# A change to a kernel

A Trainium2 kernel in raw Bass. Each change is traced through the code before it is run; then its result is given, and at the end why.

## The inputs

From the reference program:

~~~python
kernel_name = 'mk_seq_postln_d1_jaxref_r4_87d275'
~~~

The reference program's inputs, by name, type and shape:

~~~text
L0_attn_u: float32 [2, 2048, 512]
L0_attn_W_in: float32 [2184, 512]
L0_attn_conv_w: float32 [1152, 4]
L0_attn_conv_b: float32 [1152]
L0_attn_dt_bias: float32 [8]
L0_attn_A_log: float32 [8]
L0_attn_D: float32 [8]
L0_attn_norm_w: float32 [1024]
L0_attn_W_out: float32 [512, 1024]
L0_ffn_W_up: float32 [2048, 512]
L0_ffn_W_gate: float32 [2048, 512]
L0_ffn_W_down: float32 [512, 2048]
~~~

## The kernel

This version passes the check below. Parts that the changes do not touch are left out, as marked.

~~~python
from contextlib import ExitStack
import concourse.bass as bass
from concourse import mybir
F32 = mybir.dt.float32
F16 = mybir.dt.float16
ALU = mybir.AluOpType
ACT = mybir.ActivationFunctionType
AX = mybir.AxisListType
P = 128
D = 512
NB = 8
T = 512
C = T // P
H = 8
N = 64
NP = H // 2
KD = D // P
QC = H + 1
KF = 16
# ... lines 20 to 22 left out
FW = KF * D
# ... lines 24 to 31 left out
EPS = 1e-5
# ... lines 33 to 48 left out
def is_at(t, value):
    return isinstance(t, int) and t == value
# ... lines 51 to 91 left out
NQ = KF // 2
X_AT = {2: (0,), 3: (1, 2), 4: (3,), 5: (4, 5), 6: (6,)}
X_AT_FIRST = {4: (0,), 5: (1, 2), 6: (3, 4), 7: (5, 6)}
def build(nc, a, out):
    with ExitStack() as ctx:
        def sb(name, shape, dt=F32):
            return ctx.enter_context(nc.sbuf_tensor(name, shape, dt))
        def sem(name):
            return ctx.enter_context(nc.semaphore(name))
# ... lines 101 to 105 left out
        x1_dram = nc.dram_tensor("x1_dram", [NB, C, P, D], F32, kind="Internal").ap()
# ... lines 107 to 111 left out
        tanh_scale, hid_scale, out_scale = (sb(x, [P, 1]) for x in ("tanh_scale", "hid_scale", "out_scale"))
# ... lines 113 to 116 left out
        w_out = sb("w_out", [P, 2, H, D], F16)
# ... lines 118 to 134 left out
        u_tok = rows[:, 0:2 * D].rearrange("p (b d) -> p b d", b=2)
        res = rows[:, 2 * D:4 * D].rearrange("p (b d) -> p b d", b=2)
# ... lines 137 to 183 left out
        p_y = [bank(f"p_y{q}") for q in range(2)]
# ... lines 185 to 261 left out
        def factor(f, w, k, q):
# ... lines 263 to 265 left out
            elif q < 6:
                home = tail_u[:, (q - 4) * 7 + i, :]
            elif q == 6:
# ... lines 269 to 271 left out
            return home[:, (2 * w + k) * P:(2 * w + k + 1) * P]
        def halves(v):
            return v.rearrange("p (h e) -> p h e", h=2)
        def kb(v, k, n=1):
            return v[:, k * 512:(k + n) * 512]
        acc16, thz16, c16, st16, btok16, sq16, turn16, tri16 = (
            v.bitcast(F16) for v in (acc[:, :, :].rearrange("p b e -> p (b e)"), thz[:, :, :].rearrange("p b e -> p (b e)"),
                                     c_ch[:, :, :].rearrange("p b e -> p (b e)"), st[:, :, :].rearrange("p c e -> p (c e)"),
                                     b_tok[:, :, :, :].rearrange("p b c e -> p (b c e)"), sq_sum[:, :], u_raw[:, 1024:2048],
                                     tri_ones[:, :, :].rearrange("p b e -> p (b e)")))
        XS_AT = [[(kb(b, k), kb(b, k + 1)) for b, k in
               ((xs_more[:, :], 0), (xs_more[:, :], 2), (c16, 0), (turn16, 0), (turn16, 2), (btok16, 0), (acc16, 4))],
              [(kb(b, k), kb(b, k + 1)) for b, k in
               ((acc16, 0), (acc16, 2), (thz16, 0), (thz16, 2), (c16, 2), (sq16, 0))]
              + [(kb(st16, 0), kb(tri16, 0))]]
        xs_hi, xs_lo = ([[halves(XS_AT[b][j][k]) for j in range(7)] for b in range(2)] for k in range(2))
        x_f = quant[:, 0:2048].rearrange("p (k h e) -> p k h e", k=KD, h=2)
        x_first = [v[:, 0, :].bitcast(F32).rearrange("p (k h e) -> p k h e", k=2, h=2) for v in (u_hi, u_lo)]
        def quarters(upper, lower):
            at = {"B11": upper[:, :, 0, :], "B12": upper[:, :, 1, :], "B21": lower[:, :, 0, :], "B22": lower[:, :, 1, :]}
            at.update({"T1": at["B11"], "T2": at["B11"], "T3": at["B12"], "T4": at["B21"]})
            return at
        place_first, place_later = quarters(*x_first), quarters(x_f[:, 0:2, :, :], x_f[:, 2:4, :, :])
        def place(n, x):
            return (place_first if is_at(n, 0) else place_later)[x]
        cum_g_flat, grow_flat = (v[:, :, :, :].rearrange("p b c e -> p (b c e)") for v in (cum_g, grow))
        s1, u2, u3 = cum_g_flat[:, 0:512], cum_g_flat[:, 512:1024], grow_flat[:, 0:512]
        th = halves(u3)
        rest_x = [quant[:, 2048:2560], grow_flat[:, 512:1024]]
        c_a = [v[:, :, :, :].rearrange("p b c e -> p (b c e)").rearrange("p (w h e) -> p w h e", w=2, h=2) for v in (c_dec, b_dec)]
        c_b = xdt[:, :, :, :].rearrange("p b c e -> p (b c e)").rearrange("p (w h e) -> p w h e", w=2, h=2)
        flat3 = [(v[:, :, :].rearrange("p b e -> p (b e)")).bitcast(F16) for v in (x_ch, z_ch, y_ch, yg, sq)]
        flat4 = [(v[:, :, :, :].rearrange("p b c e -> p (b c e)")).bitcast(F16) for v in (seg, carry, cb_mask)]
        wout16 = w_out[:, :, :, :].rearrange("p s h e -> p (s h e)")
        raw16 = raw[:, :, :].rearrange("p b e -> p (b e)").bitcast(F16)
        PAIRS = [[kb(b, k, 4) for b, k in ((flat4[0], 0), (flat4[1], 0), (flat4[2], 0), (flat3[0], 0), (flat3[0], 4), (flat3[1], 0),
                                           (flat3[1], 4), (flat3[2], 0))],
                 [kb(b, k, 4) for b, k in ((flat3[3], 0), (flat3[4], 0), (wout16, 0), (wout16, 4), (wout16, 8), (wout16, 12),
                                           (raw16, 0), (raw16, 4))]]
        def hidden_tile(par, m, low):
            return kb(PAIRS[par][m % NQ], m // NQ + 2 * low)
        down_raw = raw16[:, 8 * 512:16 * 512].rearrange("p (m d) -> p m d", d=D)
# ... lines 314 to 320 stand in the diff
        p_down, p_x = [ring[1], ring[2]], ring[0]
        def p_chain(n, q):
            return ring[0] if is_at(n, 0) and q == 0 else (p_st, p_seg)[q % 2]
        p_prod = {2: p_y[0], 4: p_y[1], 5: p_turn, 3: p_turn}
        tern_in = [sem(f"tern_in{q}") for q in range(NQ + 1)]
        xin_in = sem("xin_in")
        xres_in = [sem(f"xres_in{k}") for k in range(2)]
        y_out = sem("y_out")
        scales_ok = sem("scales_ok")
        ssq_full = sem("ssq_full")
        ms_ok = sem("ms_ok")
        px_full = sem("px_full")
        xf_ok = sem("xf_ok")
        xt_ok = sem("xt_ok")
        xhi_ok = sem("xhi_ok")
        xlo_ok = sem("xlo_ok")
        prod = {k: sem(f"prod{k}_full") for k in range(1, 8)}
        s1_ok = sem("s1_ok")
        u2_ok = sem("u2_ok")
        u3_ok = sem("u3_ok")
        c11_ok = sem("c11_ok")
        c12_ok = sem("c12_ok")
        c21_ok = sem("c21_ok")
        c22_ok = sem("c22_ok")
        tanh_ok = sem("tanh_ok")
        act_ok = sem("act_ok")
        hid_ok = sem("hid_ok")
# ... lines 348 to 353 stand in the diff
        var_f_ok = sem("ffn_var_ok")
        rstd_f_ok = sem("ffn_rstd_ok")
        yn_ok = sem("ffn_y_ok")
        def raw_piece(m):
            home = (raw[:, 0, :], raw[:, 1, :], quant[:, 0:2048], rows[:, :], raw[:, 1, :], raw[:, 0, :])[m]
            return home[:, 0:KD * PIECES[m][1]].rearrange("p (k e) -> p k e", k=KD)
        def quantised(n):
            return not (is_at(n, 0) or is_at(n, 1) or is_at(n, NB))
        def quant_row(n, par, p):
            if isinstance(n, int):
                return 2, (n - (NB - 2)) * 4 + p
            return (0, n * 2 + (p - 2 * (Q0 + 1))) if par else (1, n * 2 + (p - 2 * Q0))
        def abs_slot(n, p):
            k = n * 4 + p - 1 if is_at(n, 0) or is_at(n, 1) else -1
            return 4 * k if 0 <= k < N_ABS // 4 else None
        def more(n):
            return not (is_at(n, NB) or is_at(n, NB - 1))
        def state_slot(n, p):
            return not (is_at(n, 0) and p == 0) and not (is_at(n, NB) and p > 0)
        def gate_slot(n, p):
            return not (is_at(n, 0) and p < 2) and not (is_at(n, NB) and p > 1)
        def run_steps(eng, step):
            step(0, 0)
            step(1, 1)
            with eng.Fori(0, QN // 2) as i:
                step(i * 2 + Q0, 0)
                step(i * 2 + (Q0 + 1), 1)
            step(NB - 2, 0)
            step(NB - 1, 1)
        def ffn_steps(eng, step):
            step(-1, 1)
            step(0, 0)
            step(1, 1)
            with eng.Fori(0, (NB - 4) // 2) as i:
                step(i * 2 + 2, 0)
                step(i * 2 + 3, 1)
            step(NB - 2, 0)
            step(NB - 1, 1)
        def has_up(t):
            return not is_at(t, NB - 1)
        def has_down(t):
# ... lines 395 to 397 left out
        def pair_at(t, par, q, back):
            if q < back:
                return (t, par, q - back + NQ) if has_down(t) else None
            return (t + 1, 1 - par, q - back) if has_up(t) else None
        def rest(t, q):
            if is_at(t, NB - 1) and q:
                return (t, q // 2) if q % 2 else None
            if not has_down(t) or q % 2 or (is_at(t, 0) and q == 0):
                return None
            return (t, q // 2 - 1) if q else (t - 1, C - 1)
# ... lines 408 to 416 left out
        def _(sp):
# ... lines 418 to 553 left out
            def load_x(n, k):
# ... lines 555 to 558 left out
                sp.dma_start(u_raw[:, 0:1024].rearrange("p (c d) -> p c d", c=C),
                             x1_dram[n].rearrange("c p d -> p c d")[:, :, k * D // 2:(k + 1) * D // 2]).then_inc(xin_in, 16)
            def load_res(n, c):
                wait_apart(sp, y_out, n * 64 + 16 * (c - 1), passed["sp"])
                sp.dma_start(rest_x[c % 2], x1_dram[n, c]).then_inc(xres_in[c % 2], 16)
            def store(n, c):
                wait_apart(sp, yn_ok, n * C + (c + 1), passed["sp"])
                sp.dma_start(out[n, c], rest_x[c % 2]).then_inc(y_out, 16)
# ... lines 567 to 592 left out
            for k, dst in enumerate((down_raw, down_rows)):
                sp.dma_start(dst.rearrange("p m d -> p (m d)").rearrange("p (n q) -> p n q", n=NB // 2),
                             tern_down[k * NB // 2:(k + 1) * NB // 2].rearrange("n p q -> p n q")).then_inc(tern_in[NQ], 16)
# ... lines 596 to 617 left out
        def _(pe):
            def dt_proj(n, par, use):
# ... lines 620 to 623 left out
                for c in range(C):
                    i = 0
                    for us, ws in ((u_hi, 0), (u_lo, 0), (u_hi, 1)):
                        for k in range(KD):
                            mm = pe.matmul(p_turn[:, c * H:(c + 1) * H], us[:, par, k * T + c * P:k * T + (c + 1) * P],
                                           w_in[:, ws, k, COL_DT:COL_DT + H], start=(i == 0), stop=(i == 3 * KD - 1))
                            i += 1
                mm.then_inc(turn_full, 1)
# ... lines 632 to 641 left out
            def ring_room(n, kind, k):
# ... lines 643 to 648 left out
                elif what == "z":
                    pe.wait_ge(z_ok, m * H + (j + 1))
                elif what == "chunk":
# ... lines 652 to 654 left out
            def tile(bank_k, col, par, full):
                i = 0
                for k in range(KD):
                    for us, ws in ((u_hi, 0), (u_lo, 0), (u_hi, 1)):
                        mm = pe.matmul(bank_k[:, :], w_in[:, ws, k, col:col + P], us[:, par, k * T:(k + 1) * T],
                                       start=(i == 0), stop=(i == 3 * KD - 1))
                        i += 1
                mm.then_inc(full, 1)
# ... lines 663 to 670 left out
            def chunk_out(n, c):
# ... lines 672 to 677 left out
                for h in range(H):
                    for ys, ws in ((y_hi, 0), (y_hi, 1), (y_lo, 0)):
                        mm = pe.matmul(ring[b][:, :], ys[:, h, c * P:(c + 1) * P], w_out[:, ws, h, :],
                                       start=(h == 0 and ys is y_hi and ws == 0),
                                       stop=(h == H - 1 and ys is y_lo))
                mm.then_inc(chunk_full, 1)
            def turn_b(n, use):
                wait_apart(pe, bc_ok, n * 3 + 3, passed["pe"])
                wait_apart(pe, turn_free, use, passed["pe"])
                for c in range(C):
                    mm = pe.transpose(p_turn[:, c * N:(c + 1) * N], b_ch[:, c * P:(c + 1) * P], ident[0:N, 0:N])
                mm.then_inc(turn_full, 1)
            def cb(n, par, use):
                pe.wait_ge(turn_free, use)
                for c in range(C):
                    mm = pe.matmul(p_turn[:, c * P:(c + 1) * P], b_ch[:, c * P:(c + 1) * P],
                                   c_ch[0:N, par, c * P:(c + 1) * P], start=True, stop=True)
                mm.then_inc(turn_full, 1)
            def turn_x(n, p, q):
                pe.wait_ge(x_ok, n * H + (2 * p - 1 + q))
                pe.wait_ge(turn_free, turn_use(n, f"x{p}{q}"))
                for c in range(C):
                    mm = pe.transpose(p_turn[:, c * P:(c + 1) * P], x_ch[:, (2 * p - 2 + q) % 4, c * P:(c + 1) * P], ident[:, :])
                mm.then_inc(turn_full, 1)
            def states(n, p):
# ... lines 703 to 705 left out
                for c in range(C):
                    for q in range(2):
                        mm = pe.matmul(p_st[q * N:(q + 1) * N, c * P:(c + 1) * P],
                                       b_dec[:, (p - 1) % 2, c, q * N:(q + 1) * N], xdt[:, q, c, :], start=True, stop=True)
                mm.then_inc(st_full, 1)
            def outputs(n, par, p):
                wait(pe, y_ok, n * H + (2 * p - 2))
                for q in range(2):
                    pe.wait_ge(m_ok, n * H + (2 * p - 1 + q))
                    for c in range(C):
                        pe.matmul(p_y[q][:, c * P:(c + 1) * P], xdt[:, q, c, :], seg[:, q, c, :], start=(c == 0), stop=False, skip_group_check=True)
# ... lines 717 to 719 left out
                for c in range(C):
                    for q in range(2):
                        at = slice(q * N, (q + 1) * N)
                        state = st[at, c - 1, :] if c else carry[at, owner, (p - 1) % 4, :]
                        mm = pe.matmul(p_y[q][:, c * P:(c + 1) * P], state, c_dec[at, (p - 1) % 2, c, :],
                                       start=False, stop=True, skip_group_check=True)
                mm.then_inc(y_full, 1)
            def sum_squares(n, use):
                pe.wait_ge(sqsum_ok, n * (H - 1) + (H - 1))
                pe.wait_ge(turn_free, use)
                for c in range(C):
                    mm = pe.matmul(p_turn[:, c:c + 1], sq_sum[:, c * P:(c + 1) * P], tri_ones[:, 1, 0:1], start=True, stop=True)
                mm.then_inc(turn_full, 1)
# ... lines 733 to 737 left out
            def turn_first(k):
# ... lines 739 to 741 left out
                for c in range(C):
                    mm = pe.transpose(p_turn[:, c * P:(c + 1) * P], u_raw[:, c * D + k * P:c * D + (k + 1) * P], ident[:, :])
                mm.then_inc(turn_full, 1)
            dt_proj(0, 0, 0)
            tile(p_y[0], COL_CB, 0, cbt_full)
# ... lines 747 to 798 left out
                        head_tile(n, par, "z", 2 * p + 1)
                    if p == 1 and not first:
                        sum_squares(n - 1, turn_use(n, "ssq"))
                        chunk_out(n - 1, 0)
                    if p == 1 and more(n):
                        dt_proj(n + 1, 1 - par, turn_use(n, "dt"))
                        cb_tile(n + 1, 1 - par)
                    if p == 1 and not first:
                        for c in range(1, C):
                            chunk_out(n - 1, c)
            run_steps(pe, step)
            def turn(n, k):
                if k % 2 == 0:
                    pe.wait_ge(xin_in, n * 32 + 8 * k)
                wait(pe, xf_ok, n * KD + (k - KD))
                for c in range(C):
                    at = c * (D // 2) + k % 2 * P
                    mm = pe.transpose(p_x[:, c * P:(c + 1) * P], u_raw[:, at:at + P], ident[:, :])
                mm.then_inc(px_full, 1)
            def product(n, par, q, j, first):
                weight, x = FACTORS[j]
                i = SPLIT.index(x)
                bank_j = p_chain(n, q) if j in (1, 6, 7) else p_prod[j]
                for w in range(2):
                    for k in range(2):
                        for xs in (xs_hi, xs_lo):
                            mm = pe.matmul(bank_j[:, w * 256:(w + 1) * 256], factor(weight, w, k, q), xs[par][i][:, k, :],
                                           start=(first and w == 0 and k == 0 and xs is xs_hi), stop=(k == 1 and xs is xs_lo),
                                           skip_group_check=True)
                mm.then_inc(prod[j], 1)
            def down(n, par, c, e):
                if c == 0:
                    pe.wait_ge(hlo_ok, n * KF + (4 * e + 4))
                if e == 0:
                    if is_at(n, 0) and c == 0:
                        pe.wait_ge(tern_in[NQ], 32)
                        pe.wait_ge(chunk_ok, NB * C)
                    wait(pe, res_ok, n * C + (c - 1))
                for m in (2 * e, 2 * e + NQ, 2 * e + 1, 2 * e + 1 + NQ):
                    for low in range(2):
                        mm = pe.matmul(p_down[c % 2][:, :], hidden_tile(par, m, low)[:, c * P:(c + 1) * P], t_down(m),
                                       start=(e == 0 and m == 0 and not low), stop=(m == KF - 1 and low == 1),
# ... lines 841 to 846 stand in the diff
                for c in range(C):
                    mm = pe.matmul(p_x[:, c:c + 1], sq_sum[:, c * P:(c + 1) * P], tri_ones[:, 1, 0:1], start=True, stop=True)
                mm.then_inc(ssq_full, 1)
            def last_chunk(c, half):
                if half == 0 and c < 2:
                    pe.wait_ge((x_ok, z_ok)[c], NB * H)
                    if c == 0:
                        pe.wait_ge(ylo_ok, NB * H - H // 2)
                if half == 0 and c >= 2:
                    pe.wait_ge(chunk_ok, (NB - 1) * C + (c - 1))
                if half == 1 and c == 0:
                    pe.wait_ge(ylo_ok, NB * H)
                for h in range(4 * half, 4 * half + 4):
                    for ys, ws in ((y_hi, 0), (y_hi, 1), (y_lo, 0)):
                        mm = pe.matmul(p_down[c % 2][:, :], ys[:, h, c * P:(c + 1) * P], w_out[:, ws, h, :],
                                       start=(h == 0 and ys is y_hi and ws == 0),
                                       stop=(h == H - 1 and ys is y_lo))
                if half:
                    mm.then_inc(chunk_full, 1)
            turn_x(NB, 0, 0)
            last_chunk(0, 0)
            turn_x(NB, 0, 1)
            last_chunk(1, 0)
            states(NB, 0)
            pe.wait_ge(tern_in[0], 16)
            pe.wait_ge(xlo_ok, 7)
            product(0, 0, 0, 1, True)
            pe.wait_ge(s1_ok, 1)
            product(0, 0, 0, 6, False)
            pe.wait_ge(turn_free, turn_use(NB, "x01") + 1)
            product(0, 0, 0, 5, True)
            outputs(NB, 0, 0)
            pe.wait_ge(u2_ok, 1)
            product(0, 0, 0, 7, False)
            pe.wait_ge(y_ok, NB * H - 1)
            product(0, 0, 0, 2, True)
            pe.wait_ge(y_ok, NB * H)
# ... lines 884 to 889 stand in the diff
                    c, e = q // 2, q % 2 * 2
                    first, second = {1: (None, (0, 1)), 2: (None, (1, 1)), 3: ((2, 0), (2, 1)),
                                     4: ((3, 0), (3, 1))}.get(q, (None, None)) if is_at(t, -1) else (None, None)
                    if has_up(t):
                        if is_at(n, 0):
                            pe.wait_ge(tern_in[q], 48 if q == 7 else 16)
                            if q == 2:
                                pe.wait_ge(st_ok, NB * 16 - 1)
                            if q == 1:
                                pe.wait_ge(m_ok, NB * H)
                        if q == 0:
                            pe.wait_ge(xlo_ok, n * 7 + 1)
                        wait(pe, u3_ok, i - 1)
                        product(n, own, q, 1, True)
                        if has_down(t):
                            down(t, par, c, e)
                        elif q == 2:
                            last_squares()
                        elif first:
                            last_chunk(*first)
                        if q == 0:
                            pe.wait_ge(xlo_ok, n * 7 + 2)
                        wait(pe, c11_ok, i)
                        product(n, own, q, 2, True)
                    if before:
                        m, its, k = before
                        pe.wait_ge(c22_ok, m * NQ + (k + 1))
                        product(m, its, k, 3, False)
                    if has_up(t):
                        if q == 0:
                            pe.wait_ge(xlo_ok, n * 7 + 6)
                        pe.wait_ge(s1_ok, i + 1)
                        product(n, own, q, 6, False)
                        if q == 0:
# ... lines 924 to 931 stand in the diff
                            pe.wait_ge(ms_ok, 1)
                        turn(t + 2, 2 * turned)
                    if has_down(t):
                        down(t, par, c, e + 1)
                    elif second:
                        last_chunk(*second)
                    if has_up(t):
                        wait(pe, c12_ok, i)
                        product(n, own, q, 5, True)
                        pe.wait_ge(u2_ok, i + 1)
                        product(n, own, q, 7, False)
                    if turned is not None:
                        turn(t + 2, 2 * turned + 1)
            ffn_steps(pe, ffn_step)
        @block.scalar
        def _(act):
            def w_hi(m):
                act.wait_ge(raw_in[m], 16)
                c0, w = PIECES[m]
                act.activation(w_in[:, 0, :, c0:c0 + w], raw_piece(m), ACT.Copy, scale=SW).then_inc(w_hi_ok, 1)
            def wout_hi(k):
                for j in range(4):
                    act.wait_ge(wout_mul_ok, 4 * k + j + 1)
                    act.activation(w_out[:, 0, 4 * k + j, :], rows[:, j * D:(j + 1) * D], ACT.Copy).then_inc(wout_hi_ok, 1)
            def magnitude(i):
                act.wait_ge(abs_in[i % 2], 16 * (i // 2 + 1))
                act.activation(quant[:, i % 2 * 2 * QW:(i % 2 + 1) * 2 * QW], quant[:, i % 2 * 2 * QW:(i % 2 + 1) * 2 * QW], ACT.Abs,
                               accum_out=abs_sum[:, i // NB, i % NB:i % NB + 1]).then_inc(abs_ok[0], 1)
            def split_u(n, par):
                act.wait_ge(u_in, n * 16 + 16)
                if not is_at(n, 0):
                    wait(act, z_full, n * H - H)
                act.activation(u_hi[:, par, :], u_raw[:, :], ACT.Copy, scale=SU).then_inc(u_hi_ok, 1)
            def conv_in(n, h):
                act.wait_ge(x_full, n * H + (h + 1))
                wait(act, x_ok, n * H + (h - 1))
                act.activation(acc[:, h % 2, :], ring[ring_bank("x", h)][:, :], ACT.Identity, bias=tap_bias[:, h:h + 1],
                               scale=taps[:, h, 3:4]).then_inc(acc_ok, 1)
            def conv_tanh(n, h):
                act.wait_ge(tap_ok, n * H * 4 + (h * 4 + 4))
                act.activation(ring[ring_bank("x", h)][:, :], acc[:, h % 2, :], ACT.Tanh, scale=1.0 / XS).then_inc(th_ok, 1)
# ... lines 973 to 1053 left out
            def x_high(n, par, j):
# ... lines 1055 to 1077 left out
                if j == 0:
                    wait(act, prod[3], n * NQ - NQ)
# ... lines 1080 to 1088 left out
            cb_in(0, p_y[0])
# ... lines 1090 to 1092 left out
            cb_tanh(0, p_y[0])
# ... lines 1094 to 1173 left out
            def chain_read(n, q, dst, full, ok, free):
                i = n * NQ + q
# ... lines 1176 to 1178 left out
            def hidden_tanh(n, q, second):
                i = n * NQ + q
                act.wait_ge(c21_ok if second else c12_ok, i + 1)
                act.wait_ge(c22_ok if second else c11_ok, i + 1)
# ... lines 1183 to 1185 left out
            def hidden_high(n, par, q, second):
                i = n * NQ + q
                act.wait_ge(hid_ok, 2 * i + (1 if second else 2))
                if q == 0 and second:
                    wait(act, down_full, n * C - C)
                hid = c_b[:, 1, :, :] if second else c_a[q % 2][:, 1, :, :]
                act.activation(halves(hidden_tile(par, q + (NQ if second else 0), 0)), hid, ACT.Copy,
# ... lines 1193 to 1199 left out
            chain_read(0, 0, s1, prod[1], s1_ok, c11_ok)
# ... lines 1201 to 1206 left out
            def ffn_step(t, par):
                n, own = t + 1, 1 - par
                for q in range(1 if is_at(t, -1) else 0, NQ):
                    before, earlier = pair_at(t, par, q, 1), pair_at(t, par, q, 2)
                    if before:
                        m, its, k = before
                        wait(act, act_ok, 2 * (m * NQ + k))
                        chain_read(m, k, u3, prod[7], u3_ok, c21_ok)
# ... lines 1215 to 1218 left out
                    if has_up(t):
                        chain_read(n, q, s1, prod[1], s1_ok, c11_ok)
# ... lines 1221 to 1233 left out
        def _(pool):
# ... lines 1235 to 1275 left out
            def add_squares(n, p, q):
# ... lines 1277 to 1281 left out
                pool.tensor_tensor(sq_sum[:, :], sq_sum[:, :], sq[:, q, :], ALU.add).then_inc(sqsum_ok, 1)
            def corrections(n, par):
                pool.wait_ge(halo_ok, n * QC - QC)
                own = corr[:, par, :, :]
                pool.tensor_tensor(own, halo[:, par, :, :], taps[:, :, 0:1].broadcast_to([P, QC, 3]),
# ... lines 1287 to 1292 left out
                pool.tensor_tensor(corr[:, par, :, 0:2], corr[:, par, :, 0:2], corr_t[:, :, 0:2], ALU.add).then_inc(corr_step, 1)
                pool.wait_ge(corr_step, n * 4 - 4)
                pool.tensor_tensor(corr[:, par, :, 0:1], corr[:, par, :, 0:1], corr_t[:, :, 2:3], ALU.add).then_inc(corr_ok, 1)
            def factor_sums(n, p):
                at = n * 16 + 4 * (p - 4 * Q0)
                wait_apart(pool, tern_ok, n * 4 + (p + 1 - 4 * Q0), passed["pool"])
                pool.tensor_tensor(factors[:, 6, :], factors[:, 0, :], factors[:, 3, :], ALU.add).then_inc(factor_step, 1)
# ... lines 1300 to 1304 left out
            def wout_scale(k):
# ... lines 1306 to 1308 left out
                for j in range(4):
                    h = 4 * k + j
                    pool.tensor_tensor(rows[:, j * D:(j + 1) * D], rows[:, j * D:(j + 1) * D],
                                       norm_s[:, h:h + 1].broadcast_to([P, D]), ALU.mult).then_inc(wout_mul_ok, 1)
            def wout_low(k):
                for j in range(4):
                    h = 4 * k + j
                    pool.wait_ge(wout_hi_ok, h + 1)
                    ins = pool.tensor_tensor(w_out[:, 1, h, :], rows[:, j * D:(j + 1) * D], w_out[:, 0, h, :], ALU.subtract)
# ... lines 1318 to 1349 left out
            def hidden(n, q, second):
                i = n * NQ + q
# ... lines 1352 to 1362 left out
            def ffn_root(n, c):
                pool.wait_ge(var_f_ok, n * C + (c + 1))
                pool.tensor_tensor(rstd_f[:, :], var_f[:, :], exponent[:, 0:1], ALU.pow).then_inc(rstd_f_ok, 1)
# ... lines 1366 to 1376 left out
            def ffn_step(t, par):
                for q in range(1 if is_at(t, -1) else 0, NQ):
                    before = pair_at(t, par, q, 1)
                    done = rest(t, q - 1) if q else None
                    if done and not is_at(t, NB - 1):
                        ffn_root(*done)
# ... lines 1383 to 1394 left out
                    if is_at(t, NB - 1) and rest(t, q):
                        ffn_root(*rest(t, q))
            ffn_steps(pool, ffn_step)
        @block.vector
        def _(dve):
# ... lines 1400 to 1404 left out
            def magnitude(i):
                dve.wait_ge(abs_in[i % 2], 16 * (i // 2 + 1))
                dve.tensor_reduce(abs_sum[:, i // NB, i % NB:i % NB + 1], quant[:, i % 2 * 2 * QW:(i % 2 + 1) * 2 * QW], AX.X,
                                  ALU.add, apply_absolute_value=True).then_inc(abs_ok[1], 1)
# ... lines 1409 to 1412 left out
            def conv(n, par, h):
                own = ring[ring_bank("x", h)]
# ... lines 1415 to 1419 left out
                dve.tensor_tensor(acc[:, buf, 0:3], acc[:, buf, 0:3], corr[:, par, h, :], ALU.add).then_inc(tap_ok, 1)
                dve.tensor_copy(halo[:, par, h, :], own[:, T - 3:T]).then_inc(halo_ok, 1)
                for k in range(3):
                    dve.wait_ge(tap_ok, base + (k + 1))
                    dve.scalar_tensor_tensor(acc[:, buf, k + 1:T], own[:, 0:T - 1 - k], taps[:, h, 2 - k:3 - k],
                                             acc[:, buf, k + 1:T], ALU.mult, ALU.add).then_inc(tap_ok, 1)
            def silu(n, h):
                dve.wait_ge(th_ok, n * H + (h + 1))
                dve.scalar_tensor_tensor(x_ch[:, h % 4, :], ring[ring_bank("x", h)][:, :], 1.0, acc[:, h % 2, :], ALU.add,
                                         ALU.mult).then_inc(x_ok, 1)
            def cb_conv(n, par, b):
# ... lines 1431 to 1433 left out
                dve.tensor_tensor(acc[:, 2, 0:3], acc[:, 2, 0:3], corr[:, par, H, :], ALU.add).then_inc(tapc_ok, 1)
                dve.tensor_copy(halo[:, par, H, :], b[:, T - 3:T]).then_inc(halo_ok, 1)
                for k in range(3):
                    dve.wait_ge(tapc_ok, n * 4 + (k + 1))
                    dve.scalar_tensor_tensor(acc[:, 2, k + 1:T], b[:, 0:T - 1 - k], taps[:, H, 2 - k:3 - k],
                                             acc[:, 2, k + 1:T], ALU.mult, ALU.add).then_inc(tapc_ok, 1)
            def cb_silu(n, par, b):
# ... lines 1441 to 1443 left out
                for half in range(2):
                    dve.scalar_tensor_tensor(c_ch[half * N:(half + 1) * N, par, :], b[0:N, :], 1.0, acc[0:N, 2, :],
                                             ALU.add, ALU.mult).then_inc(bc_ok, 1)
                dve.scalar_tensor_tensor(b_ch[:, :], b[N:P, :], 1.0, acc[N:P, 2, :], ALU.add,
                                         ALU.mult).then_inc(bc_ok, 1)
            def z_gate(n, h):
                dve.wait_ge(thz_ok, n * H + (h + 1))
                wait(dve, yg_ok, n * H + (h - 3))
                dve.scalar_tensor_tensor(z_ch[:, h % 4, :], thz[:, h % 2, :], 1.0, ring[ring_bank("z", h % H)][:, :], ALU.add,
                                         ALU.mult).then_inc(z_ok, 1)
            def dt_first(n, use):
                dve.wait_ge(turn_full, use + 1)
                dve.scalar_tensor_tensor(dt_x[:, :, :], p_turn[:, 0:C * H].rearrange("p (c h) -> p c h", c=C), INV,
                                         dt_bias[:, :].unsqueeze(1).broadcast_to([P, C, H]), ALU.mult,
                                         ALU.add).then_inc(turn_free, 1)
# ... lines 1459 to 1461 left out
            def dt_second(n):
                base = n * DT_V
                dve.wait_ge(dt_a, n * 2 + 1)
                dve.tensor_scalar(dt_w[:, :, :], dt_e[:, :, :], 1.0, 1.0 + ULP, ALU.add, ALU.max).then_inc(dt_v, 1)
                dve.wait_ge(dt_v, base + 2)
                dve.tensor_scalar(dt_m[:, :, :], dt_w[:, :, :], -1.0, None, ALU.add).then_inc(dt_v, 1)
                dve.wait_ge(dt_v, base + 3)
                dve.reciprocal(dt_r[:, :, :], dt_m[:, :, :]).then_inc(dt_v, 1)
            def dt_third(n, par):
# ... lines 1471 to 1477 left out
                dve.scalar_tensor_tensor(dts[:, par, :, :], dt_x[:, :, :], 0.0, dt_s[:, :, :], ALU.max,
                                         ALU.add).then_inc(dt_v, 1)
# ... lines 1480 to 1506 left out
            def state_update(n, par, p, c):
# ... lines 1508 to 1516 left out
                dve.scalar_tensor_tensor(after, before, grow[:, k, c, P - 1:P], p_st[:, c * P:(c + 1) * P],
                                         ALU.mult, ALU.add).then_inc(st_ok, 1)
            def skip(n, p, q):
# ... lines 1520 to 1523 left out
                dve.scalar_tensor_tensor(y_ch[:, q, :], x_ch[:, k % 4, :], d_skip[:, h:h + 1], p_y[q][:, :],
                                         ALU.mult, ALU.add).then_inc(y_ok, 1)
            def mean_square(n, use):
                k = (SY * SW) ** 2
                dve.wait_ge(turn_full, use + 1)
                dve.tensor_scalar(ms[:, :], p_turn[:, 0:C], k / (H * P), k * EPS, ALU.mult, ALU.add).then_inc(turn_free, 1)
            def residual(n, c, bank_c):
# ... lines 1531 to 1535 left out
                dve.scalar_tensor_tensor(res[:, c % 2, :], bank_c[:, :], rms[:, c:c + 1],
                                         u_tok[:, c % 2, :], ALU.mult, ALU.add).then_inc(chunk_ok, 1)
                dve.wait_ge(chunk_ok, n * C + (c + 1))
                dve.bn_stats(stats[:, c % 2, :], res[:, c % 2, :]).then_inc(stat_ok, 1)
                wait_apart(dve, stat_ok, n * C + (c + 1), passed["dve"])
                dve.bn_aggr(mv[:, c % 2, :], stats[:, c % 2, :]).then_inc(mv_ok, 1)
                dve.wait_ge(mv_ok, n * C + (c + 1))
                dve.tensor_scalar(var_e[:, c % 2:c % 2 + 1], mv[:, c % 2, 1:2], EPS, None, ALU.add).then_inc(var_ok, 1)
# ... lines 1544 to 1555 left out
            def mean_magnitude():
                for k in range(2):
                    dve.wait_ge(abs_ok[k], N_ABS // 2)
                dve.tensor_reduce(abs_col[:, :], abs_sum[:, :, :], AX.X, ALU.add).then_inc(abs_col_ok, 1)
            def ffn_scales():
                dve.wait_ge(abs_full, 1)
                dve.tensor_scalar(ffn_scale[:, :], p_st[:, 0:3], 1.0 / (FW * P), EPS_Q, ALU.mult, ALU.add).then_inc(scale_ok, 1)
# ... lines 1563 to 1583 left out
            for q, k in ((slice(0, H), 0.5 * XS), (slice(H, QC), 0.5)):
# ... lines 1585 to 1594 left out
            cb_conv(0, 0, p_y[0])
# ... lines 1596 to 1600 left out
            cb_silu(0, 0, p_y[0])
# ... lines 1602 to 1700 left out
                    if p == 1 and not first:
                        normalise(n - 1, 0)
                        residual(n - 1, 1, ring[ring_bank("chunk", 1)])
                    if p == 1 and more(n):
                        cb_silu(n + 1, 1 - par, ring[ring_bank("cb", 0)])
                        dt_second(n + 1)
                    if p == 1 and not first:
                        normalise(n - 1, 1)
                        residual(n - 1, 2, ring[ring_bank("chunk", 2)])
                        normalise(n - 1, 2)
                        residual(n - 1, 3, ring[ring_bank("chunk", 3)])
                        normalise(n - 1, 3)
            run_steps(dve, step)
            def summed(n, q, c, kept, kept_ok, j, op):
                i = n * NQ + q
                dve.wait_ge(prod[3] if c == "c12" else prod[j], i + 1)
                dve.wait_ge(kept_ok, i + 1)
                half = int(c[2]) - 1
                if c[1] == "1":
                    dst = c_a[q % 2][:, :, half, :]
                    wait(dve, hlo_ok, 2 * i - 2)
                else:
                    dst = c_b[:, :, half, :]
                    wait(dve, hlo_ok, 2 * i - 1)
                dve.tensor_tensor(dst, kept.rearrange("p (w e) -> p w e", w=2),
                                  p_prod[j][:, :].rearrange("p (w e) -> p w e", w=2), op).then_inc(
                                      {"c11": c11_ok, "c12": c12_ok, "c21": c21_ok, "c22": c22_ok}[c], 1)
            def hidden(n, q, second):
                i = n * NQ + q
                dve.wait_ge(tanh_ok, 2 * i + (1 if second else 2))
                up = c_b[:, 0, :, :] if second else c_a[q % 2][:, 0, :, :]
                dve.scalar_tensor_tensor(up, th, 1.0, up, ALU.add, ALU.mult).then_inc(act_ok, 1)
            def hidden_low(n, par, q, second):
                i = n * NQ + q
                m = q + (NQ if second else 0)
                dve.wait_ge(hhi_ok, 2 * i + (1 if second else 2))
                hid = c_b[:, 1, :, :] if second else c_a[q % 2][:, 1, :, :]
                dve.scalar_tensor_tensor(halves(hidden_tile(par, m, 1)), hid, hid_scale[:, 0:1],
                                         halves(hidden_tile(par, m, 0)), ALU.mult, ALU.subtract).then_inc(hlo_ok, 1)
            def ffn_residual(n, c):
                own = rest_x[c % 2]
# ... lines 1742 to 1752 stand in the diff
                dve.tensor_scalar(rest_x[c % 2], rest_x[c % 2], mv_f[:, 0:1], rstd_f[:, :], ALU.subtract, ALU.mult).then_inc(yn_ok, 1)
            skip(NB, 0, 0)
            skip(NB, 0, 1)
            state_update(NB - 1, 1, 3, C - 1)
            z_gate(NB, -1)
            x_low(0, 0, 5)
            within(NB, 0, 0, 0)
            x_low(0, 0, 6)
            for c in range(C - 1):
                state_update(NB, 0, 0, c)
            within(NB, 0, 0, 1)
            dve.tensor_scalar(tanh_scale[:, :], ffn_scale[:, 0:1], 0.5 / SX, None, ALU.mult).then_inc(scales_ok, 1)
            dve.tensor_scalar(hid_scale[:, :], ffn_scale[:, 0:1], 0.5 / SX / SX, None, ALU.mult).then_inc(scales_ok, 1)
            dve.tensor_tensor(out_scale[:, :], ffn_scale[:, 1:2], ffn_scale[:, 2:3], ALU.mult).then_inc(scales_ok, 1)
            dve.wait_ge(scales_ok, 3)
            skip(NB, 1, 0)
            skip(NB, 1, 1)
            summed(0, 0, "c11", s1, s1_ok, 2, ALU.add)
            def ffn_step(t, par):
# ... lines 1772 to 1777 stand in the diff
                        summed(m, k, "c21", u3, u3_ok, 4, ALU.subtract)
                    if earlier:
                        hidden_low(*earlier, False)
                    if is_at(t, -1) and q == 2:
                        k_ = (SY * SW) ** 2
                        dve.wait_ge(ssq_full, 1)
                        dve.tensor_scalar(ms[:, :], p_x[:, 0:C], k_ / (H * P), k_ * EPS, ALU.mult, ALU.add).then_inc(ms_ok, 1)
                    if has_up(t):
                        summed(n, q, "c11", s1, s1_ok, 2, ALU.add)
                    if before:
                        summed(m, k, "c12", u2, u2_ok, 5, ALU.add)
# ... lines 1789 to 1802 stand in the diff
                if is_at(t, NB - 1):
                    ffn_normalise(t, C - 1)
            ffn_steps(dve, ffn_step)
def kernel(L0_attn_u, L0_attn_W_in, L0_attn_conv_w, L0_attn_conv_b, L0_attn_dt_bias, L0_attn_A_log, L0_attn_D,
           L0_attn_norm_w, L0_attn_W_out, L0_ffn_W_up, L0_ffn_W_gate, L0_ffn_W_down):
    import numpy as np
    import concourse.bacc as bacc
    from concourse.bass_utils import run_bass_kernel_spmd
    nseq = 2
    u = np.asarray(L0_attn_u)
    u_blk = u.reshape(nseq, NB // nseq, C, P, D).transpose(1, 0, 2, 3, 4).reshape(NB, C, P, D)
    w = np.asarray(L0_attn_W_in)
    inner = H * P
    z, x, b, c, dt = w[:inner], w[inner:2 * inner], w[2 * inner:2 * inner + N], w[2 * inner + N:2 * inner + 2 * N], w[2 * inner + 2 * N:]
    xz = np.stack([x.reshape(H, P, D), z.reshape(H, P, D)], axis=1).reshape(2 * inner, D)
    w_in = np.concatenate([xz, c, b, dt], axis=0)
    def conv_rows(v):
        v = np.asarray(v).reshape(inner + 2 * N, -1)
        v = np.concatenate([v[:inner], v[inner + N:], v[inner:inner + N]], axis=0)
        return v.reshape(QC, P, -1).transpose(1, 0, 2)
    def tiles(v):
        return v.reshape(-1, P, v.shape[1]).transpose(1, 0, 2).reshape(P, -1)
    ffn = np.stack([tiles(np.asarray(v).T) for v in (L0_ffn_W_up, L0_ffn_W_gate, L0_ffn_W_down)])
    arrays = {
        "u_t": u_blk.reshape(NB, T, KD, P).transpose(0, 3, 2, 1).reshape(NB, P, KD * T),
        "u_tok": u_blk,
        "w_in": w_in.T.reshape(KD, P, WCOL).transpose(1, 0, 2),
        "w_out": tiles(np.asarray(L0_attn_W_out).T),
        "w_ffn": ffn.reshape(3, P, NB, 2 * QW).transpose(0, 2, 1, 3),
        "conv_w": conv_rows(L0_attn_conv_w),
        "conv_b": conv_rows(L0_attn_conv_b)[:, :, 0],
        "norm_w": np.asarray(L0_attn_norm_w).reshape(H, P).T,
        "dt_bias": np.asarray(L0_attn_dt_bias),
        "a_log": np.asarray(L0_attn_A_log),
        "d_skip": np.asarray(L0_attn_D),
    }
    arrays = {f"in_{k}": np.ascontiguousarray(v) for k, v in arrays.items()}
    nc = bacc.Bacc("TRN2", target_bir_lowering=False, num_devices=1)
    a = {k[3:]: nc.dram_tensor(k, v.shape, mybir.dt.from_np(v.dtype), kind="ExternalInput").ap() for k, v in arrays.items()}
    out = nc.dram_tensor("out", (NB, C, P, D), F32, kind="ExternalOutput").ap()
    build(nc, a, out)
    r = run_bass_kernel_spmd(nc, [arrays], core_ids=[0])
    got = np.asarray(r.results[0]["out"])
    return np.ascontiguousarray(got.reshape(NB // nseq, nseq, T, D).transpose(1, 0, 2, 3).reshape(nseq, NB // nseq * T, D))
~~~

## The check

Each version is built for the chip and then run in the instruction-level simulator with its race detector on. The run must end, and the outputs must be finite and agree with the reference within bounds. A version can fail by a data race, a semaphore race, a deadlock, NaN or inf, wrong values, a read of memory that it has not written, or a refusal by the build. The simulator fills memory that was never written with NaN and refuses most reads of bytes that still belong to an earlier tile.

## Change 1, to the kernel above

~~~diff
--- before.py
+++ after.py
@@ -314,7 +314,7 @@
         down_rows = rows[:, :].bitcast(F16).rearrange("p (m d) -> p m d", d=D)
         def t_down(m):
             return down_raw[:, m, :] if m < NQ else down_rows[:, m - NQ, :]
-        stats_f = sb("ffn_stats", [P, 6])
+        stats_f = sb("ffn_stats", [P, 2, 6])
         mv_f = sb("ffn_mv", [P, 2])
         var_f = sb("ffn_var_e", [P, 1])
         rstd_f = sb("ffn_rstd", [P, 1])
@@ -348,6 +348,7 @@
         hhi_ok = sem("hhi_ok")
         hlo_ok = sem("hlo_ok")
         down_full = sem("down_full")
+        down_half = sem("down_half")
         res_ok = sem("ffn_res_ok")
         stat_f_ok = sem("ffn_stat_ok")
         mv_f_ok = sem("ffn_mv_ok")
@@ -841,6 +842,16 @@
                                        skip_group_check=True)
                 if e == 3:
                     mm.then_inc(down_full, 1)
+            def last_down(par, c):
+                pe.wait_ge(res_ok, NB * C - C + c - 1)
+                for half in range(2):
+                    cols = slice(half * D // 2, (half + 1) * D // 2)
+                    for m in range(KF):
+                        for low in range(2):
+                            mm = pe.matmul(p_down[c % 2][:, cols], hidden_tile(par, m, low)[:, c * P:(c + 1) * P],
+                                           t_down(m)[:, cols], start=(half == 0 and m == 0 and not low),
+                                           stop=(m == KF - 1 and low == 1), skip_group_check=True)
+                    mm.then_inc(down_full if half else down_half, 1)
             def last_squares():
                 pe.wait_ge(sqsum_ok, NB * (H - 1))
                 pe.wait_ge(u3_ok, 1)
@@ -884,6 +895,14 @@
             product(0, 0, 0, 4, True)
             def ffn_step(t, par):
                 n, own = t + 1, 1 - par
+                if is_at(t, NB - 1):
+                    down(t, par, 0, 0)
+                    pe.wait_ge(c22_ok, NB * NQ)
+                    product(t, par, NQ - 1, 3, False)
+                    for c, e in ((0, 1), (0, 2), (1, 0), (1, 1), (1, 2), (0, 3), (1, 3), (2, 0), (2, 1), (2, 2), (2, 3)):
+                        down(t, par, c, e)
+                    last_down(par, C - 1)
+                    return
                 for q in range(1 if is_at(t, -1) else 0, NQ):
                     i = n * NQ + q
                     before = pair_at(t, par, q, 1)
@@ -924,8 +943,6 @@
                             pe.wait_ge(xlo_ok, n * 7 + 7)
                         wait(pe, c21_ok, i)
                         product(n, own, q, 4, True)
-                    else:
-                        down(t, par, c, e)
                     turned = turns_at(t, q)
                     if turned is not None:
                         if is_at(t, -1) and q == 2:
@@ -1742,11 +1759,28 @@
                 dve.wait_ge(down_full, n * C + (c + 1))
                 dve.wait_ge(xres_in[c % 2], n * 32 + 16 * (c // 2 + 1))
                 dve.scalar_tensor_tensor(own, p_down[c % 2][:, :], out_scale[:, 0:1], own, ALU.mult, ALU.add).then_inc(res_ok, 1)
+            def ffn_variance(n, c):
                 dve.wait_ge(res_ok, n * C + (c + 1))
-                dve.bn_stats(stats_f[:, :], own).then_inc(stat_f_ok, 1)
+                dve.bn_stats(stats_f[:, 0, :], rest_x[c % 2]).then_inc(stat_f_ok, 1)
                 wait_apart(dve, stat_f_ok, n * C + (c + 1), passed["dve"])
-                dve.bn_aggr(mv_f[:, :], stats_f[:, :]).then_inc(mv_f_ok, 1)
+                dve.bn_aggr(mv_f[:, :], stats_f[:, 0, :]).then_inc(mv_f_ok, 1)
                 dve.wait_ge(mv_f_ok, n * C + (c + 1))
+                dve.tensor_scalar(var_f[:, :], mv_f[:, 1:2], EPS, None, ALU.add).then_inc(var_f_ok, 1)
+            def last_residual(c):
+                dve.wait_ge(xres_in[c % 2], 16 * NB * C // 2)
+                for half in range(2):
+                    own, cols = rest_x[c % 2][:, half * D // 2:(half + 1) * D // 2], slice(half * D // 2, (half + 1) * D // 2)
+                    if half:
+                        dve.wait_ge(down_full, NB * C)
+                    else:
+                        dve.wait_ge(down_half, 1)
+                    dve.scalar_tensor_tensor(own, p_down[c % 2][:, cols], out_scale[:, 0:1], own, ALU.mult,
+                                             ALU.add).then_inc(res_ok, 1)
+                    dve.wait_ge(res_ok, NB * C + half)
+                    dve.bn_stats(stats_f[:, half, :], own).then_inc(stat_f_ok, 1)
+                dve.wait_ge(stat_f_ok, NB * C + 1)
+                dve.bn_aggr(mv_f[:, :], stats_f[:, :, :]).then_inc(mv_f_ok, 1)
+                dve.wait_ge(mv_f_ok, NB * C)
                 dve.tensor_scalar(var_f[:, :], mv_f[:, 1:2], EPS, None, ALU.add).then_inc(var_f_ok, 1)
             def ffn_normalise(n, c):
                 dve.wait_ge(rstd_f_ok, n * C + (c + 1))
@@ -1772,6 +1806,8 @@
                 n, own = t + 1, 1 - par
                 for q in range(1 if is_at(t, -1) else 0, NQ):
                     before, earlier = pair_at(t, par, q, 1), pair_at(t, par, q, 2)
+                    if is_at(t, NB - 1) and q == 0:
+                        ffn_residual(*rest(t, q))
                     if before:
                         m, its, k = before
                         summed(m, k, "c22", u3, u3_ok, 5, ALU.add)
@@ -1789,14 +1825,19 @@
                         hidden(m, k, True)
                         hidden(m, k, False)
                     done = rest(t, q - 1) if q else None
+                    if is_at(t, NB - 1) and q == 1:
+                        ffn_variance(*done)
                     if done:
                         ffn_normalise(*done)
                     for j in splits_at(t, q):
                         x_low(t + 2, par, j)
                     if before:
                         hidden_low(m, its, k, True)
-                    if rest(t, q):
+                    if is_at(t, NB - 1) and q == NQ - 1:
+                        last_residual(C - 1)
+                    elif rest(t, q) and not (is_at(t, NB - 1) and q == 0):
                         ffn_residual(*rest(t, q))
+                        ffn_variance(*rest(t, q))
                     if attention_rest(t, q) is not None:
                         residual(NB - 1, attention_rest(t, q), p_down[attention_rest(t, q) % 2])
                         normalise(NB - 1, attention_rest(t, q))
~~~

### Trace

1. The diff, hunk by hunk.
 - `stats_f` grows from [P, 6] to [P, 2, 6], 24 bytes more per partition.
 - A new semaphore, `down_half`.
 - A new PE helper `last_down`, which fills `p_down[c % 2]` in two column halves, with `down_half` after the first and `down_full` after the second.
 - PE `ffn_step` gets a straight-line body at t = 7. The old `else: down(t, par, c, e)` goes.
 - DVE: `ffn_residual` loses its statistics, which become `ffn_variance`. A new `last_residual` reads `p_down[c % 2][:, cols]` by halves.
 - DVE at t = 7: `ffn_residual(6, 3)` moves to the head of q = 0, its variance goes to q = 1, and `last_residual(3)` runs at q = 7.

2. Indices at t = 7. `rest(7, 0)` is (6, 3), and q = 1, 3, 5, 7 give (7, 0) to (7, 3). `pair_at(7, par, 0, 1)` is (7, par, 7), and `None` for q ≥ 1. `pair_at(.., 2)` is (7, par, 6) at q = 0 and (7, par, 7) at q = 1. So `product(t, par, NQ - 1, 3, False)` names the same product as the old `before`.

3. Does the moved `ffn_residual(6, 3)` block DVE? It waits for `down_full` 28, which PE gives in `down(6, .., 3, 3)` at step 6, q = 7. Step 6 needs nothing that DVE issues at step 7 up to that point. `xres_in[1]` must reach 6·32 + 32 = 224. `load_res(6, 3)` needs 32 bytes' worth of counts past 384, and that phrase is wrong in unit: see the next step.

4. Correction: `y_out` must reach 6·64 + 32 = 416, meaning that (6, 0) and (6, 1) are stored. Both are normalised during step 6, so the load can proceed. The order of the SP loop itself is left out.

5. PE's new opening. `down(7, par, 0, 0)` waits `hlo_ok` 112 + 4 = 116, which covers q = 0 and 1, done in step 6, and `res_ok` 27, the residual (6, 2) that frees bank `p_down[0]`. Next comes `c22_ok` 64. DVE produces it after the moved residual, from prod[5] and `u3_ok`, whose products were issued in step 6. `prod[3]` then reaches 64 and DVE's "c12" goes on. There is no cycle here.

6. The rest of the list. (0, 1) and (0, 2) wait `hlo_ok` 120 and 124; q = 5's False half lands at step 6, q = 7, so both are met. (1, 0) waits `res_ok` 28, the moved residual, so bank `p_down[1]` is free. (0, 3) waits 128, met at DVE q = 1 by `hidden_low(7, par, 7, False)`; (1, 3) follows it and inherits that wait. (2, 0) waits 29, the read of (7, 0). `down_full` rises in chunk order 29, 30, 31, as the DVE waits require.

7. Can `ffn_variance(6, 3)` at q = 1 deadlock with the GpSimd queue? It now sits after `hidden_low(.., False)` of pair (7, 7), while GpSimd issues `ffn_root(6, 3)` at the end of its q = 0. That would stick only if GpSimd made the False half of pair 7 after that root. The GpSimd step computes only `before`, no `earlier`, so pair 7 is handled at q = 0, ahead of the root. The body between is left out, but its only printed pair name keeps the order.

8. Counts in `last_residual(3)`. Before it, `res_ok` is 31. Half 0 makes 32 and the wait is `NB * C + half` = 32; half 1 makes 33 and waits 33. `stat_f_ok` goes 31 to 33 and the wait is 33. `mv_f_ok` reaches 32 and `var_f_ok` 32, which `ffn_root(7, 3)` wants. `xres_in[1]` waits 16·8·4/2 = 256, equal to 7·32 + 32. All exact. Both `stats_f` halves are written before `bn_aggr` reads them, and each covers 256 elements, so the merge weights them equally.

9. Accumulation in `last_down`. It waits `res_ok` 32 − 4 + 3 − 1 = 30, the residual (7, 1), the last reader of `p_down[1]`. `start` is set once, at half 0, m = 0. The Trainium skill's PSUM page states that this clears the written-bits of the whole 2 KiB bank over the quadrants written. Half 1's first matmul therefore finds clear bits in columns 256–511, overwrites, and then adds. The sums come out right by themselves.

10. What does PE do after `down_half`? The increment sits on the last matmul of half 0 into `p_down[1][:, 0:256]`. The loop goes straight on with 16 × 2 = 32 matmuls into `p_down[1][:, 256:512]`; no wait stands between the halves. On DVE, `dve.wait_ge(down_half, 1)` releases `scalar_tensor_tensor(own, p_down[c % 2][:, cols], ...)` for columns 0:256 of that same tensor, on all 128 partitions.

11. Are the halves in different banks? `p_down` is `[ring[1], ring[2]]`. A ring entry takes a 512-column F32 output of one matmul (`ring[b][:, :]` against `w_out[:, ws, h, :]`), so the 512 columns are one 2 KiB bank. Both accesses span all four quadrants.

12. Does disjointness of columns help? The Trainium skill's PSUM page says no: a TensorE write and a VectorE read of one bank and quadrant at the same time raise a collision, disjoint columns included, and the guard must be by bank and quadrant.

13. Could the accesses miss each other in time? The DVE read is 256 elements, some hundreds of nanoseconds after `down_half`. PE's second half lasts 32 matmuls of 256 columns, above 3 µs. DVE could be late only if `ffn_normalise(7, 2)` held it past `down_full`, and no semaphore forces that. Nothing orders the read after half 1's writes: DVE waits `down_full` 32 only before the second read. PE in turn waits nothing from `res_ok` 32.

14. Does any other pair share a bank like this? Elsewhere the printed readers wait for a full semaphore posted after the bank's last matmul: `down_full`, `prod[j]`, `ssq_full`. Within `product`, both 256-column halves come before `prod[j]`. The split in `last_down` is the one exception.

15. Forecast. Wait counts, written-bits, statistics and the rearranged order hold on the printed lines. The one fault is the unordered pair in bank `ring[2]`: VectorE reading columns 0:256 while TensorE writes columns 256:512, all quadrants. It is expected to show as a PSUM bank conflict under the race detector; the remaining chance is that the detector compares only bytes, which are disjoint.

Verdict before the run: it fails with a data race (chance of passing: 25 in 100).

### Result

The version failed with a data race.

~~~text
PsumBankConflict: PSUM bank conflict (core 0): DVE READ(ring2) and the earlier PE WRITE(ring2) both use PSUM bank 2, partitions 0-31, and nothing orders them: the earlier instruction is PE instruction #8685 and engine DVE is only synchronized with PE instructions through #8665.
Prior Instruction I-9016 :  PE Matmult out=[dt.float32@ring2_set+256:[[512, 128], [1, 256]]] in=[dt.float16@rows_set+768:[[4096, 128], [1, 256]], dt.float16@sq_set+1920:[[2048, 128], [1, 128]]] start_tensor_calc=False stop_tensor_calc=False tile_size=(128, 128) tile_position=(0, 0) 
Current Instruction I-17709 : DVE TensorScalarPtr wait:S[down_half]>=1 out=[dt.float32@grow_set+512:[[1024, 128], [1, 256]]] in=[dt.float32@ring2_set:[[512, 128], [1, 256]], dt.float32@out_scale_set:[[1, 128], [1, 1]], dt.float32@grow_set+512:[[1024, 128], [1, 256]]] op0=AluOpType.mult reverse0=False op1=AluOpType.add reverse1=False apply_transpose=False is_tensor_scalar_addr=False is_scalar_tensor_tensor=True is_tensor_tensor_scan=False negate_second_output=False  update:S[ffn_res_ok]++1
~~~

## Trying a fix

Steps 10 to 13 found this: half 1's PE write to `ring2+256` (I-9016, #8685) meets the DVE read of `ring2` released by `down_half` (synchronized through #8665). Half 1 needs another free bank; `p_y[0]`, last read by the "c11" sum of pair (7, 7), is free.

~~~diff
--- before.py
+++ after.py
@@ -849,6 +849,6 @@
                     for m in range(KF):
                         for low in range(2):
-                            mm = pe.matmul(p_down[c % 2][:, cols], hidden_tile(par, m, low)[:, c * P:(c + 1) * P],
-                                           t_down(m)[:, cols], start=(half == 0 and m == 0 and not low),
+                            mm = pe.matmul((p_y[0] if half else p_down[c % 2])[:, cols], hidden_tile(par, m, low)[:, c * P:(c + 1) * P],
+                                           t_down(m)[:, cols], start=(m == 0 and not low),
                                            stop=(m == KF - 1 and low == 1), skip_group_check=True)
                     mm.then_inc(down_full if half else down_half, 1)
@@ -1775,5 +1775,5 @@
                     else:
                         dve.wait_ge(down_half, 1)
-                    dve.scalar_tensor_tensor(own, p_down[c % 2][:, cols], out_scale[:, 0:1], own, ALU.mult,
+                    dve.scalar_tensor_tensor(own, (p_y[0] if half else p_down[c % 2])[:, cols], out_scale[:, 0:1], own, ALU.mult,
                                              ALU.add).then_inc(res_ok, 1)
                     dve.wait_ge(res_ok, NB * C + half)
~~~

The first DVE read stays in `ring[2]` while PE fills `p_y[0]`, and `down_full` 32 guards the second read. The old "c11" read precedes `hlo_ok` 128, which PE has awaited, so reuse is ordered. Each bank now gets its own `start`, so product 2's bits there are cleared. No count or allocation changes. What remains is a fault that the conflict hid, perhaps in `bn_aggr` over two records or in the left-out GpSimd order. Chance of passing: 88 in 100.

The patched version passed the check.

The patch cures the fault and keeps the early read: half 0 stays in `p_down[1]`, half 1 fills `p_y[0]`. The run confirms that the order accepted for this reuse holds, along with the wait counts and `bn_aggr` over two records; the patched version was not run on a chip. It gives up nothing but a bank already idle. Half 1 did not have to be the one to move: half 0 could have gone to `p_y[0]` instead.

## Why change 1 failed

The Trainium skill's PSUM page decides it: two engines on one bank and quadrant need an order, whatever the columns. Before the change `down_full` followed the last matmul of chunk (7, 3), and PE began that chunk only after waiting for `res_ok` 30, the last read of the bank.

A chip would be harmed where the two overlap in time: that page measured a TensorE write against a VectorE read on disjoint columns as `PSUM_COLLISION`, status 1004, with colliding reads mostly wrong.

The trace in hindsight. The forecast was right, by the real cause; steps 10 to 12 decided it. Step 13, "DVE could be late only if `ffn_normalise(7, 2)` held it", is false: `dve.wait_ge(xres_in[c % 2], 16 * NB * C // 2)`, a wait for 256, can hold that read too. Step 14, readers "wait for a full semaphore posted after the bank's last matmul", is false for `prod[1]` and `prod[5]`: products 6 and 3 add to those banks later. `pe.wait_ge(s1_ok, i + 1)` and the wait on `c22_ok` order them. Step 7 rested on left-out GpSimd lines; the patched version ran to its end, so no deadlock stood there. The first result settles step 15's doubt: for two engines in PSUM the detector goes by bank and quadrant, not only by bytes. Step 9's single `start` over both halves was not put to the test, as the patched version sets `start` once in each bank.

To carry over. When a matmul result is split by columns so that VectorE or ScalarE can read one part early, check that the part still being written lies in another PSUM bank, or that the write waits for the read.
